# A change to a kernel

A Trainium2 kernel in raw Bass. Each change is traced through the code before it is run; then its result is given, and at the end why.

## The inputs

From the reference program:

~~~python
kernel_name = 'mk_macaron_d1_jaxref_r8_110c62'
~~~

The reference program's inputs, by name, type and shape:

~~~text
L0_attn_hidden_states: float32 [1, 2048, 128]
L0_attn_Wq: float32 [128, 128]
L0_attn_Wk: float32 [128, 128]
L0_attn_Wv: float32 [128, 128]
L0_attn_Wg: float32 [128, 128]
L0_attn_Wo: float32 [128, 128]
L0_attn_sk_w1: float32 [128, 16]
L0_attn_sk_w2: float32 [16, 256]
L0_attn_sk_b2: float32 [256]
L0_attn_sv_w1: float32 [128, 16]
L0_attn_sv_w2: float32 [16, 256]
L0_attn_sv_b2: float32 [256]
L0_attn_gnorm_w: float32 [32]
L0_ffn_shared_gate: float32 [256, 128]
L0_ffn_shared_up: float32 [256, 128]
L0_ffn_shared_down: float32 [128, 256]
L0_ffn_gate_w: float32 [8, 128, 256]
L0_ffn_up_w: float32 [8, 128, 256]
L0_ffn_down_w: float32 [8, 256, 128]
L0_ffn_router_w: float32 [8, 128]
L0_ffn_routing_bias: float32 [8]
~~~

## The kernel

This version passes the check below. Parts that the changes do not touch are left out, as marked.

~~~python
from contextlib import ExitStack
import numpy as np
import concourse.bass as bass
from concourse import mybir
ALU = mybir.AluOpType
ACT = mybir.ActivationFunctionType
F32 = mybir.dt.float32
F16 = mybir.dt.float16
BF16 = mybir.dt.bfloat16
U32 = mybir.dt.uint32
AX_X = mybir.AxisListType.X
P = 128
T = 2048
D = 128
NC = T // P
GT = 4
NG = NC // GT
GW = GT * P
ER = 8
E = ER + 1
I = 256
IH = I // P
EW = 3 * I
H = 4
DK = D // H
M = 64
LOW = 16
HM = H * M
EPS = 1e-5
CLAMP = 32.0
SLOT_ROWS = 6 * LOW + 2
STACK = 3 * DK
STACK_AT = H * STACK + 2 * DK
XS = 64.0
WS = 64.0
HS = 16.0
WF = 3
SPF = NG * E
FIRST = ([(0, g) for g in range(NG)] + [(e, g) for e in range(1, E) for g in (0, 1)]
         + [(e, 2) for e in range(1, E)] + [(e, 3) for e in range(1, E)])
LAST = [max(s for s in range(SPF) if FIRST[s][1] == g) for g in range(NG)]
PREP = [IH * LAST[0] + 6, IH * LAST[0] + 16, IH * LAST[2] + 6]
RING = 4
BY_POOL = 2
C_ID = 0
C_TRI = C_ID + P
C_REST = C_TRI + P
C_LOW = C_REST + P
C_PART = C_LOW + 1
C_HEAD = C_PART + 1
C_IOTA = C_HEAD + H
C_COS = C_IOTA + ER
C_SIN = C_COS + NC * DK // 2
C_END = C_SIN + NC * DK // 2
def by_vector(f, g):
    return 2 if (f, g) in ((0, 0), (1, 3), (2, 2), (2, 3)) else 0
# ... lines 57 to 73 left out
def macaron_kernel(nc, x_in, consts, w_ffn, w_router, router_bias, w_qkvg, w_low, w_slots, w_out, gnorm, out):
    x_d = x_in.rearrange("(g c p) d -> g p c d", p=P, c=GT)
    out_d = out.rearrange("(g c p) d -> g p c d", p=P, c=GT)
    with ExitStack() as ctx:
        def sb(name, shape, dt=F32):
            return ctx.enter_context(nc.sbuf_tensor(name, shape, dt))
        def sem(name):
            return ctx.enter_context(nc.semaphore(name))
# ... lines 82 to 166 left out
        bank = [ctx.enter_context(nc.psum_tensor(f"bank{b}", [P, 512], F32)) for b in range(8)]
# ... lines 168 to 171 left out
        v_ps, g_ps = [bank[6]] * 3 + [bank[1]], [bank[7]] * 4
        state_ps, sum_ps, qk_ps, slots_ps, s_ps, c_ps, vturn_ps, oturn_ps = bank
        q_t_ps = slots_ps[:, 0:P]
        ksum_ps = sum_ps[:, 0:HM]
        qk_t_ps = qk_ps[:, :].bitcast(F16)
        logit_ps, o_ps = s_ps[:, 0:HM], c_ps[:, 0:P]
        vslot_t_ps, proj_ps = vturn_ps[:, 0:HM], vturn_ps[:, HM:2 * HM]
        o_t_ps, y_ps, p_t_ps = oturn_ps[:, 0:P], oturn_ps[:, P:2 * P], oturn_ps[:, HM:2 * HM]
        def stacked(q_block, k_block):
            at, step = q_block * DK, STACK_AT + (k_block - q_block) * DK
            return qk_parts[:, at:at + 2 * step].rearrange("p (a r) -> p a r", a=2)[:, :, 0:H * STACK].rearrange(
                "p a (h r) -> p a h r", h=H)[:, :, :, 0:DK]
# ... lines 184 to 202 left out
        names = ("low_turned low_hi_done low_lo_done v_projected v_copied g_projected gate_silu gate_ready "
                 "projected slots_done clip_done slots_exp rope_parts qk_done "
                 "qk_hi_done qk_lo_done qk_turned qk_t_copied q_t_copied "
                 "s_done vslot_turned vslot_copied sums_done s_mask_done raw_copied state_copied logits_done sums_ln sums_guess "
                 "sums_prod sums_inv sums_added back_done "
                 "blocks_set v_summed "
                 "logit_scaled min_done prob_done prob_summed pinv_done p_turned p_scaled "
                 "a_done a_mask_done o_done o1_done sq_done ss_done o_var_done orstd_done o2_done o3_done o_turned o_copied y_done y_added")
        S = {n: sem(n) for n in names.split()}
# ... lines 212 to 239 left out
        def _(act):
            act.dma_start(wf[:, 0, :], w_ffn[0]).then_inc(experts_loaded[0], 16)
            def split_router():
                act.wait_ge(router_loaded, 32)
                act.activation(wr_hi[:, :], wr[:, :], ACT.Copy, scale=WS).then_inc(wr_hi_done, 1)
            def split_shared():
                act.wait_ge(experts_loaded[0], 16)
                act.activation(w_hi[:, 0, :], wf[:, 0, :], ACT.Copy, scale=WS).then_inc(whi0_done, 1)
            def split_expert(e):
                act.wait_ge(experts_loaded[e], 16)
                act.activation(w_hi[:, e, :], wf[:, e % WF, :], ACT.Copy, scale=WS).then_inc(ehi_done, 1)
            def apply(k, g, first=0, end=None):
                act.wait_ge(shift_done, NG * k + g + 1)
                if NG * k + g >= 2:
                    act.wait_ge(xt_turned, NG * k + g - 1)
                last = GT - by_vector(k, g) if k or g == 0 else GT - BY_POOL
                for c in range(first, last if end is None else end):
                    i = act.activation(xn[:, g % 2, c, :], x[:, g * GT + c, :], ACT.Identity,
                                       bias=shift[:, g, c:c + 1], scale=rstd[:, g, c:c + 1])
                if end is None or end == last:
                    i.then_inc(xn_done, 1)
            def high(k, g):
                act.wait_ge(xt_turned, NG * k + g + 1)
                if k == 1:
                    act.wait_ge(up_done, IH * (LAST[g] + 1))
                if k == 2 and g == 0:
                    act.wait_ge(S["slots_done"], NC)
                    act.wait_ge(S["projected"], NC)
                act.activation(xt_hi[:, g * GW:(g + 1) * GW], xt_ps[k][g][:, :], ACT.Copy,
                               scale=XS).then_inc(xt_hi_done, 1)
# ... lines 270 to 282 left out
            def half(s, slot, ih):
                gate_half(s, ih)
                high_half(s, slot, ih)
            def scores(f):
                act.wait_ge(z_done, f + 1)
                act.activation(score[:, :, :], score_z[:, :, :], ACT.Sigmoid).then_inc(score_done, 1)
                act.preload_act_table(ACT.Silu)
# ... lines 290 to 295 left out
            def value_copy(g):
                act.wait_ge(S["v_projected"], g + 1)
                act.activation(v_all[:, g * GT:(g + 1) * GT, :], v_ps[g][:, :].rearrange("p (c d) -> p c d", d=D), ACT.Copy,
                               scale=1.0 / (XS * WS)).then_inc(S["v_copied"], 1)
            def gate_silu(g):
                act.wait_ge(S["g_projected"], g + 1)
                act.activation(gate_raw[:, g * GT:(g + 1) * GT, :], g_ps[g][:, :].rearrange("p (c d) -> p c d", d=D), ACT.Silu,
                               scale=1.0 / (XS * WS)).then_inc(S["gate_silu"], 1)
            def first_ffn():
# ... lines 305 to 321 left out
                for u in range(2 * IH, IH * SPF):
                    gate_half(u // IH, u % IH)
                    high_half((u - 1) // IH, (u - 1) // IH % NG, (u - 1) % IH)
                    if u % 4 == 0 and 4 <= u <= 4 * (E - 1):
                        split_expert(u // 4)
                    if u == 5:
                        scores(0)
                    for g in range(NG - 1):
                        if u == PREP[g] + 3:
                            apply(1, g, 0, 2)
                        elif u == PREP[g] + 4:
                            apply(1, g, 2, GT)
                        elif u == PREP[g] + 6:
                            high(1, g)
                        elif u == PREP[g] + 9:
                            low_copy(g)
                        elif u == PREP[g] + 10:
                            value_copy(g)
                        elif u == PREP[g] + 12:
                            gate_silu(g)
                high_half(SPF - 1, NG - 1, 1)
            def second_ffn():
                with act.Fori(1, E) as e:
                    for g in range(NG):
                        s = SPF + NG * e + g
                        gate_half(s, 0)
                        high_half(s - 1, (g - 1) % NG, 1)
                        gate_half(s, 1)
                        high_half(s, g, 0)
                high_half(IH * SPF - 1, NG - 1, 1)
            def slots_exponent(c, p, n):
                act.wait_ge(S["clip_done"], c + 1)
                if n >= 2:
                    act.wait_ge(S["back_done"], c - 1)
                    act.wait_ge(S["sums_added"], c - 1)
                act.activation(slots[:, p, :], clipped[:, p, :], ACT.Exp, scale=1.0 / WS).then_inc(S["slots_exp"], 1)
            def qk_high(c, p, n):
                act.wait_ge(S["qk_done"], c + 1)
                if n >= 1:
                    act.wait_ge(S["qk_turned"], c)
                act.activation(stacked(0, 0), qk[:, p, :].rearrange("p (a h d) -> p a h d", a=2, h=H), ACT.Copy)
                act.activation(stacked(1, 2), qk[:, p, :].rearrange("p (a h d) -> p a h d", a=2, h=H), ACT.Copy).then_inc(S["qk_hi_done"], 1)
            def copy_qk_parts(c, p, n):
                act.wait_ge(S["qk_turned"], c + 1)
                if n >= 2:
                    act.wait_ge(S["s_done"], c - 1)
                act.activation(qk_t[0:STACK, p, :, :], qk_t_ps[0:STACK, :].rearrange("p (a t) -> p a t", a=2 * H), ACT.Copy).then_inc(S["qk_t_copied"], 1)
            def copy_q(c, p, n):
                act.wait_ge(S["qk_turned"], c + 1)
                act.activation(q_t[:, p, :], q_t_ps, ACT.Copy).then_inc(S["q_t_copied"], 1)
            def sums_log(c, p, n):
                act.wait_ge(S["sums_done"], c + 1)
                if n >= 1:
                    act.wait_ge(S["sums_inv"], c)
                act.activation(slot_ln[:, 0:HM], ksum_ps, ACT.Ln)
                act.wait_ge(S["v_summed"], c + 1)
                act.activation(slot_ln[:, HM:2 * HM], v_sums[:, p, :, :].rearrange("p a t -> p (a t)"), ACT.Ln).then_inc(S["sums_ln"], 1)
            def sums_first_inverse(c, p, n):
                act.wait_ge(S["sums_ln"], c + 1)
                act.activation(slot_i0[:, :], slot_ln[:, :], ACT.Exp, scale=-1.0).then_inc(S["sums_guess"], 1)
            def copy_value_slots(c, p, n):
                act.wait_ge(S["vslot_turned"], c + 1)
                act.wait_ge(S["v_summed"], c + 1)
                if n >= 2:
                    act.wait_ge(S["a_done"], c - 1)
                for j in range(2):
                    rows = slice(j * M, (j + 1) * M)
                    i = act.activation(vslot_t[rows, p, :, j, :], vslot_t_ps[rows, :].rearrange("p (a b) -> p a b", a=2), ACT.Copy)
                i.then_inc(S["vslot_copied"], 1)
            def copy_state(c, p, n):
                if n >= 1:
                    act.wait_ge(S["back_done"], c)
                    if n >= 2:
                        act.wait_ge(S["state_copied"], c - 1)
                    act.activation(state_raw[:, :], state_ps[:, 0:HM + 4 * DK], ACT.Copy).then_inc(S["raw_copied"], 1)
            def soft_exp(c, p, n):
                act.wait_ge(S["min_done"], c + 1)
                if n >= 1:
                    act.wait_ge(S["p_turned"], c)
                    act.wait_ge(S["prob_summed"], c)
                for h in range(H):
                    hs = slice(h * M, (h + 1) * M)
                    i = act.activation(prob[:, hs], logit[:, hs], ACT.Exp, scale=-1.0, bias=logit_min[:, h:h + 1])
                i.then_inc(S["prob_done"], 1)
            def o_square(c, p, n):
                act.wait_ge(S["o1_done"], c + 1)
                if n >= 1:
                    act.wait_ge(S["ss_done"], c)
                act.activation(o_sq[:, :], o1[:, :], ACT.Square).then_inc(S["sq_done"], 1)
            def copy_o(c, p, n):
                act.wait_ge(S["o_turned"], c + 1)
                if n >= 1:
                    act.wait_ge(S["y_done"], c)
                act.activation(o_t[:, :], o_t_ps, ACT.Copy).then_inc(S["o_copied"], 1)
            def attn_step(i, n):
                front, mid, last, end = stages(i, n)
                if mid:
                    sums_log(*mid)
                if mid:
                    sums_first_inverse(*mid)
                if n == NC:
                    apply(2, 0)
                if front:
                    qk_high(*front)
                if front:
                    copy_state(*front)
                if front:
                    slots_exponent(*front)
                if n == 1:
                    act.preload_act_table(ACT.Silu)
                    gate_silu(3)
                    act.preload_act_table_set("natural_log_exp_and_others")
                if end:
                    copy_o(*end)
                if n == NC:
                    high(2, 0)
                if front:
                    copy_qk_parts(*front)
                if front:
                    copy_value_slots(*front)
                if mid:
                    soft_exp(*mid)
                if last:
                    o_square(*last)
                if front:
                    copy_q(*front)
            act.preload_act_table(ACT.Silu)
            first_ffn()
            gate_silu(2)
            act.preload_act_table_set("natural_log_exp_and_others")
            zero = stages(0, 0)[0]
            qk_high(*zero)
            slots_exponent(*zero)
            apply(1, 3)
            copy_qk_parts(*zero)
            copy_value_slots(*zero)
            high(1, 3)
            copy_q(*zero)
            low_copy(3)
            value_copy(3)
            attention(act, attn_step)
            fifteen, out14, out15 = stages(NC + 1, NC + 1)[2], stages(NC + 1, NC + 1)[3], stages(NC + 2, NC + 2)[3]
            apply(2, 1)
            act.preload_act_table(ACT.Silu)
            gate_half(SPF, 0)
            copy_o(*out14)
            high(2, 1)
            high_half(SPF, 0, 0)
            gate_half(SPF, 1)
            o_square(*fifteen)
            high_half(SPF, 0, 1)
            apply(2, 2)
            gate_half(SPF + 1, 0)
            copy_o(*out15)
            high_half(SPF + 1, 1, 0)
            high(2, 2)
            gate_half(SPF + 1, 1)
            high_half(SPF + 1, 1, 1)
            apply(2, 3)
            gate_half(SPF + 2, 0)
            high(2, 3)
            high_half(SPF + 2, 2, 0)
            gate_half(SPF + 2, 1)
            high_half(SPF + 2, 2, 1)
            act.preload_act_table(ACT.Sigmoid)
            scores(1)
            gate_half(SPF + 3, 0)
            high_half(SPF + 3, 3, 0)
            gate_half(SPF + 3, 1)
            second_ffn()
        @block.gpsimd
        def _(pool):
            def root(dst, src, n):
                if n:
                    pool.wait_ge(rstd_done, n)
                nc.gpsimd.tensor_scalar(var_e[:, 0:dst.shape[1]], src, EPS, None, ALU.add).then_inc(var_done, 1)
                pool.wait_ge(var_done, n + 1)
                nc.gpsimd.tensor_tensor(dst, var_e[:, 0:dst.shape[1]], power[:, 0:dst.shape[1]], ALU.pow).then_inc(rstd_done, 1)
            def tokens(f, first, end):
                for g in range(first, end):
                    pool.wait_ge(mv_done, NG * f + g + 1)
                    if f and g == 0:
# ... lines 504 to 509 left out
            def apply(g):
                pool.wait_ge(shift_done, g + 1)
                if g >= 2:
                    pool.wait_ge(xt_turned, g - 1)
                for c in range(GT - BY_POOL, GT):
                    i = nc.gpsimd.tensor_scalar(xn[:, g % 2, c, :], x[:, g * GT + c, :], rstd[:, g, c:c + 1], shift[:, g, c:c + 1],
                                                ALU.mult, ALU.add)
                i.then_inc(xn_pool_done, 1)
            def rest_of(s, slot, ih):
                pool.wait_ge(hhi_done, IH * s + ih + 1)
                nc.gpsimd.tensor_tensor(h_lo[:, slot, ih, :], h32[:, (IH * slot + ih) % RING, :], h_hi[:, slot, ih, :],
                                        ALU.subtract).then_inc(hlo_done, 1)
# ... lines 522 to 527 left out
            def route_weights(f):
                pool.wait_ge(route_step, 8 * f + 7)
                if f:
                    pool.wait_ge(added, 2 * SPF)
                nc.gpsimd.tensor_tensor(wts[:, :, 1:E], pick[:, 0, :, :], pick[:, 1, :, :], ALU.add).then_inc(route_step, 1)
            def root_o(c, p, n):
                pool.wait_ge(S["o_var_done"], c + 1)
                if n >= 1:
                    pool.wait_ge(S["o3_done"], c)
                nc.gpsimd.tensor_tensor(o_rstd[:, :], o_var[:, :], power[:, 0:H], ALU.pow).then_inc(S["orstd_done"], 1)
            def scale_low(scaled):
                pool.wait_ge(attn_loaded, 16 * 9)
                nc.gpsimd.tensor_scalar(scaled, wlow[:, :].unsqueeze(1).broadcast_to([P, 3, 2 * LOW]), WS, None,
                                        ALU.mult).then_inc(wscaled, 1)
            def scale_qkvg(scaled):
                pool.wait_ge(wlo_done, 1)
                nc.gpsimd.tensor_scalar(scaled, wqkvg[:, :], WS, None, ALU.mult).then_inc(wscaled, 1)
            def split_high(hi, scaled, n):
                pool.wait_ge(wscaled, n + 1)
                nc.gpsimd.tensor_copy(hi, scaled).then_inc(whi_done, 1)
            def split_low(lo, scaled, hi, n):
                pool.wait_ge(whi_done, n + 1)
                nc.gpsimd.tensor_tensor(lo, scaled, hi, ALU.subtract).then_inc(wlo_done, 1)
            rows = slice(0, SLOT_ROWS)
            def scale_slots():
                pool.wait_ge(wlo_done, 2)
                nc.gpsimd.tensor_scalar(wsc[rows, :], wslots[rows, :], WS, None, ALU.mult).then_inc(wscaled, 1)
            def slots_part():
                pool.wait_ge(whi_done, 3)
                pool.wait_ge(consts_loaded, 16)
                nc.gpsimd.tensor_scalar(wslots[rows, :], wslots_hi[rows, :], cst[rows, C_PART:C_PART + 1], None, ALU.mult)
            def slots_low():
                nc.gpsimd.tensor_scalar(wsc[rows, :], wsc[rows, :], cst[rows, C_LOW:C_LOW + 1], None,
                                        ALU.mult).then_inc(wscaled, 1)
            def slots_stack():
                pool.wait_ge(wscaled, 4)
                nc.gpsimd.tensor_tensor(wslots_st[rows, :], wsc[rows, :], wslots[rows, :], ALU.add).then_inc(wlo_done, 1)
# ... lines 565 to 581 left out
            def ident_half():
                pool.wait_ge(ident_loaded, 16)
                nc.gpsimd.tensor_copy(ident16[:, :], ident).then_inc(ones_set, 1)
            def gates_of(g):
                pool.wait_ge(S["gate_silu"], g + 1)
                for c in range(g * GT, (g + 1) * GT):
                    i = nc.gpsimd.tensor_tensor(gates[:, c, :], gate_raw[:, c, :], gn[:, :], ALU.mult)
                i.then_inc(S["gate_ready"], 1)
# ... lines 590 to 661 left out
            def qk_low(c, p, n):
                pool.wait_ge(S["qk_hi_done"], c + 1)
                pool.wait_ge(S["qk_done"], c + 1)
                nc.gpsimd.tensor_tensor(stacked(2, 1), qk[:, p, :].rearrange("p (a h d) -> p a h d", a=2, h=H),
                                        stacked(0, 0), ALU.subtract).then_inc(S["qk_lo_done"], 1)
            def gate_o(c, p, n):
                pool.wait_ge(S["o1_done"], c + 1)
                if n >= 1:
                    pool.wait_ge(S["o3_done"], c)
                nc.gpsimd.tensor_tensor(o2[:, :], o1[:, :], gates[:, c, :], ALU.mult).then_inc(S["o2_done"], 1)
            def attn_step(i, n):
                front, mid, last, end = stages(i, n)
                if front:
                    rope_add(*front)
# ... lines 676 to 683 left out
                if n == 1:
                    gates_of(3)
                    pool.wait_ge(S["gate_ready"], NG)
                if last:
                    gate_o(*last)
            def before():
                tokens(2, 0, 1)
# ... lines 691 to 694 left out
            tokens(1, 3, NG)
            zero = stages(0, 0)[0]
            rope_add(*zero)
            qk_low(*zero)
            gates_of(2)
            attention(pool, attn_step, before)
# ... lines 701 to 710 left out
        def _(dve):
            def split_router():
                dve.wait_ge(wr_hi_done, 1)
                nc.vector.scalar_tensor_tensor(wr_lo[:, :], wr[:, :], WS, wr_hi[:, :], ALU.mult, ALU.subtract).then_inc(wr_split, 1)
            def split_shared():
                dve.wait_ge(whi0_done, 1)
                nc.vector.scalar_tensor_tensor(w_lo[:, 0, :], wf[:, 0, :], WS, w_hi[:, 0, :], ALU.mult, ALU.subtract).then_inc(wlo0_done, 1)
            def split_expert(e):
                dve.wait_ge(ehi_done, e)
                nc.vector.scalar_tensor_tensor(w_lo[:, e, :], wf[:, e % WF, :], WS, w_hi[:, e, :], ALU.mult, ALU.subtract).then_inc(elo_done, 1)
# ... lines 721 to 737 left out
            def moments(f, g):
                spread(f, g, 0, GT)
                gather(f, g)
            def apply(f, g):
                dve.wait_ge(rstd_done, NG * f + g + 1)
                if NG * f + g >= 2:
                    dve.wait_ge(xt_turned, NG * f + g - 1)
                for c in range(GT - by_vector(f, g), GT):
                    i = nc.vector.tensor_scalar(xn[:, g % 2, c, :], x[:, g * GT + c, :], mv[:, g, c, 0:1], rstd[:, g, c:c + 1],
                                                ALU.subtract, ALU.mult)
                i.then_inc(xn_last_done, 1)
            def low_part(f, g):
                dve.wait_ge(xt_hi_done, NG * f + g + 1)
                nc.vector.scalar_tensor_tensor(xt_lo[:, g * GW:(g + 1) * GW], xt_ps[f][g][:, :], XS,
                                               xt_hi[:, g * GW:(g + 1) * GW], ALU.mult,
                                               ALU.subtract).then_inc(xt_lo_done, 1)
# ... lines 754 to 759 left out
            def routed(f, n):
                dve.wait_ge(route_step, 8 * f + n)
# ... lines 762 to 772 left out
            def route_sum(f):
                routed(f, 2)
                nc.vector.tensor_copy(top_af[:, :, :], top_at[:, :, 0:2])
                nc.vector.tensor_tensor(top_sum[:, :], top[:, :, 0], top[:, :, 1], ALU.add).then_inc(route_step, 1)
            def route_inverse(f):
                routed(f, 3)
                nc.vector.reciprocal(top_inv[:, :], top_sum[:, :]).then_inc(route_step, 1)
# ... lines 780 to 808 left out
            def low_rest(g):
                dve.wait_ge(S["low_hi_done"], g + 1)
                rows = slice(4 * LOW, 6 * LOW)
                nc.vector.scalar_tensor_tensor(low_st[rows, g * GW:(g + 1) * GW], low_ps[g][rows, :], 1.0 / (XS * WS),
                                               low_st[rows, g * GW:(g + 1) * GW], ALU.mult,
                                               ALU.subtract).then_inc(S["low_lo_done"], 1)
# ... lines 815 to 853 left out
                    for g in range(NG - 1):
                        if u == PREP[g]:
                            spread(1, g, 0, 2)
                        elif u == PREP[g] + 1:
                            spread(1, g, 2, GT)
                            gather(1, g)
                        elif u == PREP[g] + 7:
                            low_part(1, g)
                        elif u == PREP[g] + 10:
                            low_rest(g)
                for s in (SPF - 2, SPF - 1):
                    for j in range(2):
                        add_half(s, *FIRST[s], j)
            def second_step(s, e, g, e2):
                for ih in range(IH):
                    hidden(s, g, ih)
                    add_half(s - 2, e if g >= 2 else e2, (g - 2) % NG, ih)
            def second_ffn():
                second_step(SPF + NG, 1, 0, 0)
                route_sum(1)
                route_inverse(1)
                second_step(SPF + NG + 1, 1, 1, 0)
                route_share(1)
                route_pick(1)
                routed(1, 8)
                for g in range(2, NG):
                    second_step(SPF + NG + g, 1, g, 0)
                with dve.Fori(2, E) as e:
                    for g in range(NG):
                        second_step(SPF + NG * e + g, e, g, e - 1)
                for g in (NG - 2, NG - 1):
                    for j in range(2):
                        add_half(SPF + NG * (E - 1) + g, E - 1, g, j)
            def rope_multiply(c, p, n):
                if n >= 1:
                    dve.wait_ge(S["qk_done"], c)
                dve.wait_ge(S["projected"], c + 1)
                half = DK // 2
                src = proj_ps.rearrange("p (a b j) -> p a b j", b=2, j=half)
                dst = rope_s[:, :].rearrange("p (a b j) -> p a b j", b=2, j=half)
                cos = cst[:, bass.ds(C_COS + c * half, half)]
                sin = cst[:, bass.ds(C_SIN + c * half, half)]
                nc.vector.tensor_tensor(rope_c[:, :].rearrange("p (a j) -> p a j", j=half),
                                        proj_ps.rearrange("p (a j) -> p a j", j=half),
                                        cos.unsqueeze(1).broadcast_to([P, 4 * H, half]), ALU.mult)
                nc.vector.tensor_tensor(dst[:, :, 0, :], src[:, :, 1, :],
                                        sin.unsqueeze(1).broadcast_to([P, 2 * H, half]), ALU.mult)
                nc.vector.tensor_tensor(dst[:, :, 1, :], src[:, :, 0, :],
                                        sin.unsqueeze(1).broadcast_to([P, 2 * H, half]), ALU.mult).then_inc(S["rope_parts"], 1)
            def clip_slots(c, p, n):
                dve.wait_ge(S["slots_done"], c + 1)
                if n >= 2:
                    dve.wait_ge(S["slots_exp"], c - 1)
                nc.vector.tensor_scalar(clipped[:, p, :], slots_ps[:, :], CLAMP * WS, -CLAMP * WS, ALU.min,
                                        ALU.max).then_inc(S["clip_done"], 1)
            def mask_s(c, p, n):
                dve.wait_ge(S["s_done"], c + 1)
                if n >= 2:
                    dve.wait_ge(S["logits_done"], c - 1)
                nc.vector.tensor_tensor(s_masked[:, p, :, :], s_ps[:, :].rearrange("p (h t) -> p h t", h=H),
                                        tri.unsqueeze(1).broadcast_to([P, H, P]), ALU.mult).then_inc(S["s_mask_done"], 1)
            def value_sums(c, p, n):
                dve.wait_ge(S["vslot_turned"], c + 1)
                if n >= 2:
                    dve.wait_ge(S["sums_prod"], c - 1)
                if n >= 1:
                    dve.wait_ge(S["v_summed"], c)
                for a in range(2):
                    i = nc.vector.tensor_tensor_scan(v_sums[:, p, a, :], ones32[:, :], vslot_t_ps[:, a * P:(a + 1) * P],
                                                     v_sums[:, 1 - p, a, P - 1:P], ALU.mult, ALU.add)
                i.then_inc(S["v_summed"], 1)
            def sums_product(c, p, n):
                dve.wait_ge(S["sums_guess"], c + 1)
                if n >= 1:
                    dve.wait_ge(S["sums_inv"], c)
                nc.vector.tensor_tensor(slot_zi[:, 0:HM], ksum_ps, slot_i0[:, 0:HM], ALU.mult)
                nc.vector.tensor_tensor(slot_zi[:, HM:2 * HM], v_sums[:, p, :, :].rearrange("p a t -> p (a t)"), slot_i0[:, HM:2 * HM],
                                        ALU.mult).then_inc(S["sums_prod"], 1)
            def sums_inverse(c, p, n):
                dve.wait_ge(S["sums_prod"], c + 1)
                nc.vector.scalar_tensor_tensor(slot_inv[:, p, :], slot_zi[:, :], 2.0, slot_i0[:, :], ALU.subtract,
                                               ALU.mult).then_inc(S["sums_inv"], 1)
            def soft_scale(c, p, n):
                dve.wait_ge(S["logits_done"], c + 1)
                dve.wait_ge(S["sums_inv"], c + 1)
                if n >= 1:
                    dve.wait_ge(S["prob_done"], c)
                nc.vector.scalar_tensor_tensor(logit[:, :], logit_ps, DK ** -0.5, slot_inv[:, p, 0:HM], ALU.mult,
                                               ALU.mult).then_inc(S["logit_scaled"], 1)
            def soft_min(c, p, n):
                dve.wait_ge(S["logit_scaled"], c + 1)
                lv = logit[:, :].rearrange("p (h m) -> p h m", h=H)
                nc.vector.tensor_reduce(logit_min[:, :], lv, AX_X, ALU.min).then_inc(S["min_done"], 1)
            def prob_scale(c, p, n):
                dve.wait_ge(S["p_turned"], c + 1)
                dve.wait_ge(S["sums_inv"], c + 1)
                if n >= 2:
                    dve.wait_ge(S["o_done"], c - 1)
                nc.vector.scalar_tensor_tensor(p_t[:, p, :, :].rearrange("p a t -> p (a t)"), p_t_ps, -1.0, slot_inv[:, p, HM:2 * HM],
                                               ALU.mult, ALU.mult).then_inc(S["p_scaled"], 1)
            def prob_total(c, p, n):
                dve.wait_ge(S["prob_done"], c + 1)
                nc.vector.reduce_sum(prob_sum[:, :], prob[:, :].rearrange("p (h m) -> p h m", h=H), AX_X).then_inc(S["prob_summed"], 1)
            def prob_invert(c, p, n):
                dve.wait_ge(S["prob_summed"], c + 1)
                if n >= 2:
                    dve.wait_ge(S["o1_done"], c - 1)
                nc.vector.reciprocal(prob_inv[:, p, :], prob_sum[:, :]).then_inc(S["pinv_done"], 1)
            def mask_a(c, p, n):
                dve.wait_ge(S["a_done"], c + 1)
                if n >= 1:
                    dve.wait_ge(S["o_done"], c)
                nc.vector.tensor_tensor(a_masked[:, :, :], c_ps[:, :].rearrange("p (h t) -> p h t", h=H),
                                        tri.unsqueeze(1).broadcast_to([P, H, P]), ALU.mult).then_inc(S["a_mask_done"], 1)
            def norm_shares(c, p, n):
                dve.wait_ge(S["o_done"], c + 1)
                dve.wait_ge(S["pinv_done"], c + 1)
                if n >= 1:
                    dve.wait_ge(S["o2_done"], c)
                    dve.wait_ge(S["sq_done"], c)
                nc.vector.tensor_tensor(o1[:, :].rearrange("p (h d) -> p h d", h=H), o_ps.rearrange("p (h d) -> p h d", h=H),
                                        prob_inv[:, p, :].unsqueeze(2).broadcast_to([P, H, DK]), ALU.mult).then_inc(S["o1_done"], 1)
            def norm_squares(c, p, n):
                dve.wait_ge(S["sq_done"], c + 1)
                nc.vector.reduce_sum(o_ss[:, :], o_sq[:, :].rearrange("p (h d) -> p h d", h=H), AX_X).then_inc(S["ss_done"], 1)
            def norm_variance(c, p, n):
                dve.wait_ge(S["ss_done"], c + 1)
                if n >= 1:
                    dve.wait_ge(S["orstd_done"], c)
                nc.vector.tensor_scalar(o_var[:, :], o_ss[:, :], DK * EPS, None, ALU.add).then_inc(S["o_var_done"], 1)
            def norm_apply(c, p, n):
                dve.wait_ge(S["orstd_done"], c + 1)
                dve.wait_ge(S["o2_done"], c + 1)
                if n >= 1:
                    dve.wait_ge(S["o_turned"], c)
                nc.vector.scalar_tensor_tensor(o3[:, :].rearrange("p (h d) -> p h d", h=H), o2[:, :].rearrange("p (h d) -> p h d", h=H),
                                               DK ** 0.5, o_rstd[:, :].unsqueeze(2).broadcast_to([P, H, DK]), ALU.mult,
                                               ALU.mult).then_inc(S["o3_done"], 1)
            def add_y(c, p, n):
                dve.wait_ge(S["y_done"], c + 1)
                nc.vector.tensor_tensor(x[:, c, :], y_ps, x[:, c, :], ALU.add).then_inc(S["y_added"], 1)
            def attn_step(i, n):
                front, mid, last, end = stages(i, n)
                if front:
                    rope_multiply(*front)
                if end:
                    norm_squares(*end)
                if last:
                    prob_total(*last)
                if last:
                    prob_scale(*last)
                if end:
                    norm_variance(*end)
                if front:
                    clip_slots(*front)
                if last:
                    prob_invert(*last)
                if mid:
                    sums_product(*mid)
                if end:
                    norm_apply(*end)
                if mid:
                    sums_inverse(*mid)
                if n == NC:
                    moments(2, 1)
                if last:
                    mask_a(*last)
                if mid:
                    soft_scale(*mid)
                if front:
                    value_sums(*front)
                if end:
                    add_y(*end)
                if mid:
                    soft_min(*mid)
                if last:
                    norm_shares(*last)
                if n == NC:
                    low_part(2, 0)
                if front:
                    mask_s(*front)
            def before():
                moments(2, 0)
            nc.vector.memset(zero16[:, :], 0.0).then_inc(zeros_set, 1)
            nc.vector.memset(wts[:, :, 0:1], 0.5 / (WS * HS)).then_inc(shared_set, 1)
            first_ffn()
            zero = stages(0, 0)[0]
            moments(1, 3)
            clip_slots(*zero)
            rope_multiply(*zero)
            apply(1, 3)
            value_sums(*zero)
            low_part(1, 3)
            mask_s(*zero)
            low_rest(3)
            attention(dve, attn_step, before)
            fifteen, out14, out15 = stages(NC + 1, NC + 1)[2], stages(NC + 1, NC + 1)[3], stages(NC + 2, NC + 2)[3]
            norm_squares(*out14)
            prob_total(*fifteen)
            prob_scale(*fifteen)
            norm_variance(*out14)
            prob_invert(*fifteen)
            norm_apply(*out14)
            mask_a(*fifteen)
            low_part(2, 1)
            hidden(SPF, 0, 0)
            add_y(*out14)
            norm_shares(*fifteen)
            moments(2, 2)
            norm_squares(*out15)
            norm_variance(*out15)
            hidden(SPF, 0, 1)
            norm_apply(*out15)
            apply(2, 2)
            add_y(*out15)
            moments(2, 3)
            hidden(SPF + 1, 1, 0)
            low_part(2, 2)
            hidden(SPF + 1, 1, 1)
            apply(2, 3)
            add_half(SPF, 0, 0, 0)
            hidden(SPF + 2, 2, 0)
            add_half(SPF, 0, 0, 1)
            low_part(2, 3)
            hidden(SPF + 2, 2, 1)
            route_z(1)
            add_half(SPF + 1, 0, 1, 0)
            hidden(SPF + 3, 3, 0)
            route_best(1)
            add_half(SPF + 1, 0, 1, 1)
            hidden(SPF + 3, 3, 1)
            route_which(1)
            second_ffn()
        @block.tensor
        def _(pe):
            mm = nc.tensor.matmul
            def turn(k, g):
                n = NG * k + g
                pe.wait_ge(xn_done, n + 1)
                if k == 0 and g:
                    pe.wait_ge(xn_pool_done, g)
                elif by_vector(k, g):
                    pe.wait_ge(xn_last_done, k + g - 1 if k == 2 else k + 1)
                if k == 2 and g == 0:
                    pe.wait_ge(S["v_summed"], NC)
                    pe.wait_ge(S["vslot_copied"], NC)
                elif k == 2 and g == 3:
                    pe.wait_ge(S["y_added"], NC)
                elif k:
                    pe.wait_ge(xt_lo_done, n)
                    if g == 0:
                        pe.wait_ge(z_done, 1)
                    elif g < 3:
                        pe.wait_ge(S["v_copied"], g)
                    else:
                        pe.wait_ge(added, 2 * SPF)
                elif g >= 2:
                    pe.wait_ge(xt_lo_done, n - 1)
                for c in range(GT):
                    i = nc.tensor.transpose(xt_ps[k][g][:, c * P:(c + 1) * P], xn[:, g % 2, c, :], ident)
                i.then_inc(xt_turned, 1)
# ... lines 1115 to 1126 left out
            def wcols(parts, e, at, n):
                return parts[:, e, at:at + n]
# ... lines 1129 to 1190 left out
            def second_ffn():
# ... lines 1192 to 1197 left out
                for g in (NG - 2, NG - 1):
                    for j in range(2):
                        down_half(SPF + NG * (E - 1) + g, g, E - 1, j)
            def keep_busy(ps, count):
                for _ in range(count):
                    mm(ps[:, 0:HM + 4 * DK], zero16[:, 0:P], zero16[:, :], start=True, stop=True)
            def three(dst, a, b, signal):
                mm(dst, a[0], b[0], start=True, stop=False)
                mm(dst, a[0], b[1], start=False, stop=False)
                mm(dst, a[1], b[0], start=False, stop=True).then_inc(signal, 1)
            def low_project(g):
                ts = slice(g * GW, (g + 1) * GW)
                pe.wait_ge(xt_lo_done, NG + g + 1)
                if g == 0:
                    pe.wait_ge(wlo_done, 2)
                else:
                    pe.wait_ge(S["gate_silu"], g)
                three(low_ps[g], (wlow_hi[:, :, :], wlow_lo[:, :, :]), (xt_hi[:, ts], xt_lo[:, ts]), S["low_turned"])
# ... lines 1216 to 1223 left out
            def value_project(g):
                if g == 3:
                    pe.wait_ge(hmul_done, IH * SPF)
                token_project(g, v_ps[g], 2 * D, S["v_projected"])
            def gate_project(g):
                pe.wait_ge(S["low_lo_done"], g + 1)
                token_project(g, g_ps[g], 3 * D, S["g_projected"])
            def project(c, p, n):
                if n >= 1:
                    pe.wait_ge(S["v_summed"], c)
                    pe.wait_ge(S["vslot_copied"], c)
                else:
                    pe.wait_ge(S["v_copied"], NG - 1)
                three(proj_ps, (xt_hi[:, bass.ds(c * P, P)], xt_lo[:, bass.ds(c * P, P)]),
                      (wqkvg_hi[:, 0:2 * D], wqkvg_lo[:, 0:2 * D]), S["projected"])
            def slot_logits(c, p, n):
# ... lines 1240 to 1246 left out
                mm(slots_ps[:, :], low_st[0:SLOT_ROWS, bass.ds(c * P, P)], wslots_st[0:SLOT_ROWS, :], start=True,
                   stop=True).then_inc(S["slots_done"], 1)
            def turn_qk(c, p, n):
                pe.wait_ge(S["qk_lo_done"], c + 1)
                pe.wait_ge(S["clip_done"], c + 1)
                if n >= 1:
                    pe.wait_ge(S["qk_t_copied"], c)
                nc.tensor.transpose(q_t_ps, qk[:, p, 0:D], ident)
                for a in range(2):
                    for h in range(H):
                        at = a * STACK_AT + h * STACK
                        i = nc.tensor.transpose(qk_t_ps[0:STACK, (a * H + h) * P:(a * H + h + 1) * P], qk_parts[:, at:at + STACK], ident16[:, :])
                i.then_inc(S["qk_turned"], 1)
            def scores(c, p, n):
                pe.wait_ge(S["qk_t_copied"], c + 1)
                if n >= 1:
                    pe.wait_ge(S["logit_scaled"], c)
                else:
                    pe.wait_ge(added, 2 * SPF)
                for h in range(H):
                    i = mm(s_ps[:, h * P:(h + 1) * P], qk_t[0:STACK, p, H + h, :], qk_t[0:STACK, p, h, :], start=True, stop=True)
                i.then_inc(S["s_done"], 1)
            def turn_v(c, p, n):
                pe.wait_ge(S["slots_exp"], c + 1)
                pe.wait_ge(S["rope_parts"], c + 1)
                for a in range(2):
                    i = nc.tensor.transpose(vslot_t_ps[:, a * P:(a + 1) * P], slots[:, p, HM + a * P:HM + (a + 1) * P], ident)
                i.then_inc(S["vslot_turned"], 1)
            def running_sums(c, p, n):
                pe.wait_ge(S["slots_exp"], c + 1)
                if n == 0:
                    pe.wait_ge(S["v_copied"], NG)
                mm(ksum_ps, tri, slots[:, p, 0:HM], start=(n == 0), stop=True, skip_group_check=True).then_inc(S["sums_done"], 1)
# ... lines 1280 to 1285 left out
            def logits_of_chunk(c, p, n):
                pe.wait_ge(S["s_mask_done"], c + 1)
                for h in range(H):
                    hs = slice(h * M, (h + 1) * M)
                    i = mm(logit_ps[:, hs], s_masked[:, p, h, :], slots[:, p, hs], start=(n == 0), stop=True, skip_group_check=True)
                i.then_inc(S["logits_done"], 1)
            def add_sums(c, p, n):
                pe.wait_ge(S["sums_prod"], c + 1)
                mm(ksum_ps, rest, slots[:, p, 0:HM], start=False, stop=True, skip_group_check=True).then_inc(S["sums_added"], 1)
            def add_state(c, p, n):
                if n >= 1:
                    pe.wait_ge(S["raw_copied"], c)
                mm(state_ps[:, 0:HM], qk[:, p, D:2 * D], slots[:, p, 0:HM], start=False, stop=True, skip_group_check=True)
                for a in range(2):
                    i = mm(state_ps[:, HM + a * 2 * DK:HM + (a + 1) * 2 * DK], slots[:, p, HM + a * P:HM + (a + 1) * P],
                           v_all[:, c, a * 2 * DK:(a + 1) * 2 * DK], start=False, stop=True, skip_group_check=True)
                i.then_inc(S["back_done"], 1)
            def turn_p(c, p, n):
                pe.wait_ge(S["prob_done"], c + 1)
                if n >= 1:
                    pe.wait_ge(S["p_scaled"], c)
                else:
                    pe.wait_ge(S["gate_silu"], NG)
                if n >= 2:
                    pe.wait_ge(S["y_added"], c - 1)
                for a in range(2):
                    i = nc.tensor.transpose(p_t_ps[:, a * P:(a + 1) * P], prob[:, a * P:(a + 1) * P], ident)
                i.then_inc(S["p_turned"], 1)
            def weights_a(c, p, n):
                pe.wait_ge(S["p_scaled"], c + 1)
                pe.wait_ge(S["vslot_copied"], c + 1)
                if n >= 1:
                    pe.wait_ge(S["o1_done"], c)
                for a in range(2):
                    for j in range(2):
                        i = mm(c_ps[:, (2 * a + j) * P:(2 * a + j + 1) * P], vslot_t[:, p, a, j, :], p_t[:, p, a, :], start=True, stop=True)
                i.then_inc(S["a_done"], 1)
            def outputs(c, p, n):
                pe.wait_ge(S["a_mask_done"], c + 1)
                for h in range(H):
                    hs = slice(h * DK, (h + 1) * DK)
                    if n >= 1 and h % 2 == 0:
                        pair = slice(h * DK, (h + 2) * DK)
                        mm(o_ps[:, pair], p_t[:, p, h // 2, :], state[:, p, HM + h * DK:HM + (h + 2) * DK],
                           start=True, stop=True, skip_group_check=True)
                    i = mm(o_ps[:, hs], a_masked[:, h, :], v_all[:, c, hs], start=(n == 0), stop=True, skip_group_check=True)
                i.then_inc(S["o_done"], 1)
            def turn_o(c, p, n):
                pe.wait_ge(S["o3_done"], c + 1)
                if n >= 1:
                    pe.wait_ge(S["y_added"], c)
                if n + 1 < NC:
                    pe.wait_ge(S["p_scaled"], c + 2)
                nc.tensor.transpose(o_t_ps, o3[:, :], ident).then_inc(S["o_turned"], 1)
            def out_proj(c, p, n):
                pe.wait_ge(S["o_copied"], c + 1)
                mm(y_ps, o_t[:, :], wo[:, :], start=True, stop=True).then_inc(S["y_done"], 1)
            def attn_step(i, n):
                front, mid, last, end = stages(i, n)
                if front:
                    project(*front)
                if mid:
                    running_sums(*mid)
                if last:
                    turn_p(*last)
                if mid and n < NC:
                    add_state(*mid)
                if front:
                    slot_logits(*front)
                keep_busy(c_ps, BUSY.get((n, "slot_logits"), 0))
                if mid:
                    logits_of_earlier(*mid)
                if mid:
                    logits_of_chunk(*mid)
                keep_busy(c_ps, BUSY.get((n, "logits_of_chunk"), 0))
                if last:
                    weights_a(*last)
                if mid and n < NC:
                    add_sums(*mid)
                if n == NC:
                    turn(2, 0)
                keep_busy(c_ps, BUSY.get((n, "add_sums"), 0))
                if end:
                    turn_o(*end)
                if front:
                    turn_v(*front)
                keep_busy(c_ps, BUSY.get((n, "turn_v"), 0))
                if front:
                    turn_qk(*front)
                keep_busy(c_ps, BUSY.get((n, "turn_qk"), 0))
                if end:
                    out_proj(*end)
                if last:
                    outputs(*last)
                if front:
                    scores(*front)
                keep_busy(c_ps, BUSY.get((n, "scores"), 0))
            pe.wait_ge(zeros_set, 1)
            keep_busy(bank[0], 20)
            pe.wait_ge(ident_loaded, 16)
            first_ffn()
            pe.wait_ge(hmul_done, IH * SPF)
            mm(state_ps[:, 0:HM + 4 * DK], zero16[:, 0:P], zero16[:, :], start=True, stop=True, skip_group_check=True)
            pe.wait_ge(consts_loaded, 16)
            pe.wait_ge(ones_set, 3)
            zero = stages(0, 0)[0]
            project(*zero)
            slot_logits(*zero)
            keep_busy(qk_ps, 6)
            turn_v(*zero)
            turn_qk(*zero)
            keep_busy(sum_ps, 4)
            turn(1, 3)
            scores(*zero)
            low_project(3)
            value_project(3)
            gate_project(3)
            attention(pe, attn_step)
            fifteen, out14, out15 = stages(NC + 1, NC + 1)[2], stages(NC + 1, NC + 1)[3], stages(NC + 2, NC + 2)[3]
            turn_p(*fifteen)
            unit(SPF, 0, 0, 0, NG * 2 + 1)
            weights_a(*fifteen)
            turn(2, 1)
            turn_o(*out14)
            unit(SPF, 0, 0, 1)
            out_proj(*out14)
            outputs(*fifteen)
            unit(SPF + 1, 0, 1, 0, NG * 2 + 2)
            turn(2, 2)
            turn_o(*out15)
            unit(SPF + 1, 0, 1, 1)
            out_proj(*out15)
            down_half(SPF, 0, 0, 0)
            unit(SPF + 2, 0, 2, 0, NG * 2 + 3)
            down_half(SPF, 0, 0, 1)
            turn(2, 3)
            unit(SPF + 2, 0, 2, 1)
            down_half(SPF + 1, 1, 0, 0)
            for g in range(NG):
                router(1, g)
            unit(SPF + 3, 0, 3, 0, NG * 2 + 4)
            down_half(SPF + 1, 1, 0, 1)
            unit(SPF + 3, 0, 3, 1)
            second_ffn()
BUSY = {(1, "add_sums"): 5, (1, "logits_of_chunk"): 5, (1, "slot_logits"): 6, (1, "turn_qk"): 5}
def stages(i, n):
    return [(i - late, (n - late) % 2, n - late) if 0 <= n - late < NC else None
            for late in range(4)]
def attention(eng, step, before=None):
    for i in range(1, 4):
        step(i, i)
    with eng.Fori(2, NC // 2) as k:
        step(2 * k, 4)
        step(2 * k + 1, 5)
    if before:
        before()
    step(NC, NC)
def kernel(**inputs):
    import numpy as _np
    import concourse.bacc as _bacc
    from concourse import mybir as _mybir
    from concourse.bass_utils import run_bass_kernel_spmd as _run
    a = {k.replace("L0_", ""): _np.asarray(v) for k, v in inputs.items()}
    gate = _np.concatenate([a["ffn_shared_gate"].T[None], a["ffn_gate_w"]])
    up = _np.concatenate([a["ffn_shared_up"].T[None], a["ffn_up_w"]])
    down = _np.concatenate([a["ffn_shared_down"].T[None], a["ffn_down_w"]])
    down = down.reshape(E, IH, P, D).transpose(0, 2, 1, 3).reshape(E, P, IH * D)
    slots = _np.zeros((P, 2 * HM), _np.float32)
    slots[0:LOW, 0:HM] = a["attn_sk_w2"]
    slots[LOW:2 * LOW, HM:] = a["attn_sv_w2"]
    slots[2 * LOW, 0:HM] = a["attn_sk_b2"]
    slots[2 * LOW, HM:] = a["attn_sv_b2"]
    arrays = {
        "x": a["attn_hidden_states"].reshape(T, D),
        "consts": constants(),
        "w_ffn": _np.concatenate([gate, up, down], axis=2),
# ... lines 1462 to 1467 left out
        "gnorm": _np.broadcast_to(_np.tile(a["attn_gnorm_w"], H), (P, D)),
# ... lines 1469 to 1471 left out
    args = [nc.dram_tensor(k, v.shape, _mybir.dt.from_np(v.dtype), kind="ExternalInput").ap() for k, v in arrays.items()]
    args.append(nc.dram_tensor("out_dram", (T, D), _mybir.dt.float32, kind="ExternalOutput").ap())
# ... lines 1474 to 1477 left out
~~~

## The check

Each version is built for the chip and then run in the instruction-level simulator with its race detector on. The run must end, and the outputs must be finite and agree with the reference within bounds. A version can fail by a data race, a semaphore race, a deadlock, NaN or inf, wrong values, a read of memory that it has not written, or a refusal by the build. The simulator fills memory that was never written with NaN and refuses most reads of bytes that still belong to an earlier tile. The race detector takes semaphore waits and drains, with what follows from them, as order. Queue order serves between TensorE's matmuls and transposes, except in the row-tile case below; on another engine it does not order a compute instruction's write after an earlier compute instruction's read, whatever the distance. It also counts as data races, when nothing orders them, two engines on one PSUM bank and 32-partition quadrant, reads included; two matmuls from different row tiles of one tiling mode into one bank and quadrant; and two Pool instructions in which different Q7 cores both read or both write the same 16 partitions, the cores being counted from each operand's start partition. A wait on an engine's compute instruction covers its earlier compute instructions. Most reads of SBUF or PSUM bytes last written under another tensor's name are refused, padding included.

## Change 1, to the kernel above

~~~diff
--- before.py
+++ after.py
@@ -381,7 +381,6 @@
                 act.activation(slot_i0[:, :], slot_ln[:, :], ACT.Exp, scale=-1.0).then_inc(S["sums_guess"], 1)
             def copy_value_slots(c, p, n):
                 act.wait_ge(S["vslot_turned"], c + 1)
-                act.wait_ge(S["v_summed"], c + 1)
                 if n >= 2:
                     act.wait_ge(S["a_done"], c - 1)
                 for j in range(2):
@@ -431,14 +430,14 @@
                     act.preload_act_table(ACT.Silu)
                     gate_silu(3)
                     act.preload_act_table_set("natural_log_exp_and_others")
+                if n == NC:
+                    high(2, 0)
+                if front:
+                    copy_value_slots(*front)
+                if front:
+                    copy_qk_parts(*front)
                 if end:
                     copy_o(*end)
-                if n == NC:
-                    high(2, 0)
-                if front:
-                    copy_qk_parts(*front)
-                if front:
-                    copy_value_slots(*front)
                 if mid:
                     soft_exp(*mid)
                 if last:
@@ -996,12 +995,14 @@
                 front, mid, last, end = stages(i, n)
                 if front:
                     rope_multiply(*front)
-                if end:
-                    norm_squares(*end)
+                if mid:
+                    mask_s(*mid)
                 if last:
                     prob_total(*last)
                 if last:
                     prob_scale(*last)
+                if end:
+                    norm_squares(*end)
                 if end:
                     norm_variance(*end)
                 if front:
@@ -1030,8 +1031,6 @@
                     norm_shares(*last)
                 if n == NC:
                     low_part(2, 0)
-                if front:
-                    mask_s(*front)
             def before():
                 moments(2, 0)
             nc.vector.memset(zero16[:, :], 0.0).then_inc(zeros_set, 1)
@@ -1044,7 +1043,6 @@
             apply(1, 3)
             value_sums(*zero)
             low_part(1, 3)
-            mask_s(*zero)
             low_rest(3)
             attention(dve, attn_step, before)
             fifteen, out14, out15 = stages(NC + 1, NC + 1)[2], stages(NC + 1, NC + 1)[3], stages(NC + 2, NC + 2)[3]
@@ -1345,6 +1343,8 @@
                 if front:
                     project(*front)
                 if mid:
+                    scores(*mid)
+                if mid:
                     running_sums(*mid)
                 if last:
                     turn_p(*last)
@@ -1360,6 +1360,11 @@
                 keep_busy(c_ps, BUSY.get((n, "logits_of_chunk"), 0))
                 if last:
                     weights_a(*last)
+                if front:
+                    turn_v(*front)
+                if front:
+                    turn_qk(*front)
+                keep_busy(c_ps, BUSY.get((n, "turn_qk"), 0))
                 if mid and n < NC:
                     add_sums(*mid)
                 if n == NC:
@@ -1367,18 +1372,10 @@
                 keep_busy(c_ps, BUSY.get((n, "add_sums"), 0))
                 if end:
                     turn_o(*end)
-                if front:
-                    turn_v(*front)
-                keep_busy(c_ps, BUSY.get((n, "turn_v"), 0))
-                if front:
-                    turn_qk(*front)
-                keep_busy(c_ps, BUSY.get((n, "turn_qk"), 0))
+                if last:
+                    outputs(*last)
                 if end:
                     out_proj(*end)
-                if last:
-                    outputs(*last)
-                if front:
-                    scores(*front)
                 keep_busy(c_ps, BUSY.get((n, "scores"), 0))
             pe.wait_ge(zeros_set, 1)
             keep_busy(bank[0], 20)
@@ -1396,7 +1393,6 @@
             turn_qk(*zero)
             keep_busy(sum_ps, 4)
             turn(1, 3)
-            scores(*zero)
             low_project(3)
             value_project(3)
             gate_project(3)
~~~

### Trace

1. Hunks in order.
 - ACT `copy_value_slots`: drops `wait_ge(S["v_summed"], c + 1)`; it reads `vslot_t_ps` (bank 6, columns 0:256) and writes `vslot_t`.
 - ACT `attn_step`: order becomes high(2,0), copy_value_slots, copy_qk_parts, copy_o.
 - DVE `attn_step`: `mask_s(*mid)` placed second, norm_squares after prob_scale, `mask_s(*front)` removed; the `mask_s(*zero)` prologue call goes.
 - PE `attn_step`: `scores(*mid)` after project; turn_v and turn_qk before add_sums; outputs before out_proj; `scores(*front)` removed; the `turn_v` keep_busy goes (BUSY has no such key, so it was zero). Prologue `scores(*zero)` goes.

2. Bank 6 (`vturn_ps`). Who reads it? DVE `value_sums` reads `vslot_t_ps[:, a * P:(a + 1) * P]` after `vslot_turned >= c+1`, then increments `v_summed`. ACT `copy_value_slots` reads the same bank, all four quadrants over its two row halves, also after `vslot_turned >= c+1`. Before the change ACT waited on `v_summed >= c+1`, hence on DVE's read. Does another ACT wait now give that order?

3. ACT waits ahead of copy_value_slots for chunk c = 0, in the prologue: qk_high (`qk_done`), slots_exponent (`clip_done`), apply(1,3) (`shift_done`, `xt_turned`), copy_qk_parts (`qk_turned >= 1`), copy_value_slots. DVE there runs moments(1,3), clip_slots, rope_multiply, apply(1,3), value_sums(0). The ACT waits reach only clip_slots and rope_multiply through PE's turn_v and turn_qk, plus shift_done and xt_turned(NG+1), from earlier work. None follows value_sums(0), which waits on the very `vslot_turned` that releases ACT.

4. Does the opposite order hold: DVE value_sums after ACT's copy? Its waits are `vslot_turned >= c+1`, `sums_prod >= c-1` and `v_summed >= c`. `vslot_copied` is not among them. In the prologue, DVE operations before value_sums(0) include clip_slots and rope_multiply, waiting `slots_done` and `projected`, and apply(1,3), waiting `rstd_done` and `xt_turned`; none of these comes from ACT's copy. So on chunk 0 the two reads of bank 6 are unordered both ways.

5. Steady trip, i = 1 onward. ACT before copy_value_slots(c): sums_log(mid) waits `v_summed >= c` for mid c-1, so it covers value_sums(c-1) only; then sums_first_inverse, qk_high, copy_state, slots_exponent. DVE before value_sums(c): sums_product waits `sums_guess` and soft_scale waits `logits_done` and `sums_inv`. `sums_guess` precedes the copy on ACT, so it orders nothing after the copy. The same pair remains open: ACT reads bank 6 rows 0:64 and 64:128, DVE reads all 128 partitions. The Trainium skill's PSUM page says that reads against reads by two engines in one bank and quadrant collide, and the check counts reads too.

6. Might the DVE read still be covered because proj_ps in the same bank is guarded? project(c+1) waits both `v_summed` and `vslot_copied`; that orders PE after both, not the two against each other. The suspicion stays open as a finding.

7. Moved PE order: is there a deadlock? At step n=1, project(1) waits `v_summed >= 1` and `vslot_copied >= 1`, both set in prologues. scores(mid=0) waits `qk_t_copied >= 1`, set in ACT's prologue, and `added >= 2 * SPF`, produced by first_ffn. DVE mask_s(0) comes after rope_multiply(1), which waits `projected >= 2`; PE issues project(1) first. ACT's sums_log(0) needs running_sums(0), which follows scores(0). logits_of_chunk(0) needs `s_mask_done >= 1`. No cycle there.

8. turn_v(c) waits `slots_exp`, `rope_parts`; turn_qk waits `qk_lo_done`, `clip_done`, and `qk_t_copied >= c`. weights_a(last) ahead of them waits `p_scaled` and `vslot_copied`, from chunk c-2. DVE clip_slots(front) comes after prob_scale(last), which turn_p released earlier. copy_o(end) now sits after copy_qk_parts: it waits `o_turned`, and turn_o follows turn_qk; soft_exp after it needs logits, already issued. norm_apply(end) needs o2_done. outputs before out_proj waits mask_a, which needs weights_a. These close without a cycle.

9. Buffer reuse for later scores: `qk_t` slot p is read by scores(c) at step c+1. copy_qk_parts(c+1) writes the other slot, and copy_qk_parts(c+2) waits `s_done >= c+1`. s_ps: scores(c) at n waits `logit_scaled >= c`, soft_scale(c-1) in the preceding step. At i = 16, scores(15) still runs as mid, so the last chunk is kept. attn_step lines and slot_logits/logits_of_earlier are partly left out; nothing rests on them.

10. Weighing. The schedule looks live and the values keep their producers. The certain fault is the first-chunk pair: ACT's vslot_t copy and DVE's scan both start on `vslot_turned`, with no path either way, in one bank and quadrant. The forecast is a data race, a PSUM bank conflict.

Verdict before the run: it fails with a data race (chance of passing: 4 in 100).

### Result

The version failed with a data race.

~~~text
PsumBankConflict: PSUM bank conflict (core 0): Activation READ(bank6) and the earlier DVE READ(bank6) both use PSUM bank 6, partitions 0-31, and nothing orders them: the earlier instruction is DVE instruction #351 and engine Activation is only synchronized with DVE instructions through #347.
Prior Instruction I-2324 : DVE TensorScalarPtr out=[dt.float32@v_sums_set+128:[[512, 128], [1, 128]]] in=[dt.float32@ones32_set:[[128, 128], [1, 128]], dt.float32@v_sums_set+511:[[512, 128], [1, 1]], dt.float32@bank6_set+128:[[512, 128], [1, 128]]] op0=AluOpType.mult reverse0=False op1=AluOpType.add reverse1=False apply_transpose=False is_tensor_scalar_addr=False is_scalar_tensor_tensor=True is_tensor_tensor_scan=True negate_second_output=False  update:S[v_summed]++1
Current Instruction I-628 : ACT Activation wait:S[vslot_turned]>=1 out=[dt.float32@vslot_t_set:[[1024, 64], [256, 2], [1, 128]]] in=[dt.float32@bank6_set:[[512, 64], [1, 256]], 0, 1, 0] func=ActivationFunctionType.Copy 
~~~

## Trying a fix

Step 5 found it. The Prior Instruction, I-2324, is `value_sums(0)`; the Current one, I-628, is `copy_value_slots(0)`, released by `vslot_turned` >= 1. Activation knows DVE only through #347, not #351. Restoring the dropped `v_summed` wait puts the ACT read of bank 6 after the scan.

~~~diff
--- before.py
+++ after.py
@@ -382,4 +382,5 @@
             def copy_value_slots(c, p, n):
                 act.wait_ge(S["vslot_turned"], c + 1)
+                act.wait_ge(S["v_summed"], c + 1)
                 if n >= 2:
                     act.wait_ge(S["a_done"], c - 1)
~~~

The scan increments `v_summed` at its second instruction, so the wait orders both bank 6 reads in every chunk. The new risk is a cycle: before `value_sums(front)` DVE needs `weights_a(last)`, `scores(mid)` and `slots_exponent(front)`, none of which needs this copy of the same step. A left-out wait around `logits_of_earlier` may hide a second fault on bank 4, which now holds the scores for a shorter time. Passing is the likelier outcome. Chance of passing: 82 in 100.

The patched version passed the check.

The run confirms that the restored line closes the bank 6 pair and that the moves kept by the patch complete; the patched version was not run on a chip. It cures the fault. Given up are the wait's removal and any overlap of `copy_value_slots` with the scan. A wait on `vslot_copied` in `value_sums` would also order the pair. The forecast's left-out wait was a guess, and "for a shorter time" was not tested. "Step 5 found it" names the wrong step: the reported pair is that of chunk 0, which steps 3 and 4 found, while step 5 is about the later chunks.

## Why change 1 failed

Two engines may not use one PSUM bank and quadrant with nothing ordering them, reads included: the check as stated and the Trainium skill's PSUM page both say so. Before the change the deleted wait protected these lines. A chip would be harmed if the reads overlap: that page reports the collision error for ScalarE-read with VectorE-read and mostly wrong data for colliding readers.

The trace in hindsight. The forecast was right, and by the real cause. Steps 2 to 4 decided it.

Step 3 writes "xt_turned(NG+1)", which is wrong if it is meant as the threshold. For `apply(1, 3)` the threshold is NG * 1 + 3 - 1 = 6, that is NG + 2; the verdict does not depend on it.

Step 7's `added`, "produced by first_ffn", rests on the left-out `add_half`, and `shift_done` in step 3 on left-out lines. Step 9's "nothing rests on them" says too much: `turn_qk` waits on `clip_done`, which `clip_slots` gives only after `slots_done`, so the finding of no cycle in steps 7 and 8 also rests on the left-out lines of `slot_logits`. Steps 7 to 9 closed the moved scores, mask and transposes; the patched version keeps those moves and passes, which agrees. Step 5's steady-trip pair was not reported separately; the same wait covers it.

To carry over. When a change drops a wait before a PSUM read, list every access by another engine to that bank and quadrant, read or write, whichever semaphore releases it, and look for a path of waits between the two in one direction or the other, since read against read also collides.
